# A change to a kernel

A Trainium2 kernel in raw Bass. Each change is traced through the code before it is run; then its result is given, and at the end why.

## The inputs

From the reference program:

~~~python
kernel_name = 'mk_conv_seq_d4_conv_nchw64_r4_9de1a8'
~~~

The reference program's inputs, by name, type and shape:

~~~text
x: float32 [8, 16, 64, 64]
L0_conv_ln_w: float32 [16]
L0_conv_ln_b: float32 [16]
L0_conv_w01: float32 [16, 1, 1, 7]
L0_conv_b01: float32 [16]
L0_conv_w11: float32 [16, 1, 1, 11]
L0_conv_b11: float32 [16]
L0_conv_w21: float32 [16, 1, 1, 21]
L0_conv_b21: float32 [16]
L0_conv_w02: float32 [16, 1, 7, 1]
L0_conv_b02: float32 [16]
L0_conv_w12: float32 [16, 1, 11, 1]
L0_conv_b12: float32 [16]
L0_conv_w22: float32 [16, 1, 21, 1]
L0_conv_b22: float32 [16]
L0_conv_proj_w: float32 [16, 16]
L0_conv_proj_b: float32 [16]
L1_conv_gauss_kernel: float32 [9, 9]
L1_conv_w1: float32 [16, 32]
L1_conv_b1: float32 [32]
L1_conv_w2: float32 [32, 1]
L1_conv_b2: float32 [1]
L2_conv_shift1: float32 [1, 16, 1, 1]
L2_conv_shift2: float32 [1, 16, 1, 1]
L2_conv_weight: float32 [16, 16, 3, 3]
L2_conv_w1: float32 [1, 16, 1, 1]
L2_conv_gamma: float32 [16]
L2_conv_beta: float32 [16]
L2_conv_running_mean: float32 [16]
L2_conv_running_var: float32 [16]
L3_conv_gauss_kernel: float32 [9, 9]
L3_conv_w1: float32 [16, 32]
L3_conv_b1: float32 [32]
L3_conv_w2: float32 [32, 1]
L3_conv_b2: float32 [1]
~~~

## The kernel

This version passes the check below. Parts that the changes do not touch are left out, as marked.

~~~python
from contextlib import ExitStack
import numpy as np
import concourse.bass as bass
from concourse import mybir
F32 = mybir.dt.float32
ALU = mybir.AluOpType
ACT = mybir.ActivationFunctionType
P = 128
B, C, H, W = 8, 16, 64, 64
HEADS = 8
CP = C // HEADS
PIX = H * W
BANK = 512
ROWS = BANK // W
CHUNKS = PIX // BANK
PXT = PIX // P
KW = (21, 11, 7)
# ... lines 18 to 20 left out
R = KG // 2
BLK = 8
PADDED = H + 2 * R
CB = W // BLK
# ... lines 25 to 27 left out
HALF = B // 2
OFF_BAND = -1e34
LN_EPS = 1e-5
L2_EPS_SQ = 1e-24
NORM_EPS = 1e-5
VECS = ["ln_w", "ln_b", "proj_b", "shift1", "shift2", "gamma", "beta", "mean", "var", "w1",
        "g1_b1", "g1_b2", "g3_b1", "g3_b2"]
VEC = {name: i for i, name in enumerate(VECS)}
def spread(ap, shape):
    return ap.broadcast_to(list(shape))
def build(nc, d, out):
    keep = ExitStack()
    with keep:
        def sb(stack, name, shape):
            return stack.enter_context(nc.sbuf_tensor(name, shape, F32))
        def sem(name):
            return keep.enter_context(nc.semaphore(name))
        ident = sb(keep, "ident", [P, P])
        vec = sb(keep, "vec", [P, len(VECS)])
        ones = sb(keep, "ones", [P, 1])
        pad_a = sb(keep, "pad_a", [P, PADDED, PADDED])
        pad_b = sb(keep, "pad_b", [P, PADDED, PADDED])
        ps = keep.enter_context(nc.psum_tensor("ps", [P, 8, BANK], F32))
        zeroed = sem("zeroed")
        with ExitStack() as l0:
# ... lines 53 to 70 stand in the diff
            blur(nc, sem, lambda n, s: sb(g, "g1_" + n, s), "g1", d, ident, vec, ps, pad_a, pad_a, None)
        with ExitStack() as c:
# ... lines 73 to 79 stand in the diff
    tpart = sb("tpart", [P, len(KW), 2, HEADS, W])
    nb = len(KW) * C + 1
    bias_lhs = sb("bias_lhs", [nb, 2])
    bias_rhs = sb("bias_rhs", [nb, C])
    xc = sb("xc", [P, PIX])
    sq = sb("sq", [P, PIX])
    var = sb("var", [P, PXT * B])
    std = sb("std", [P, PXT * B])
    rstd = sb("rstd", [P, PXT, B])
    wide = sb("wide", [P, PXT, CP, B, HEADS])
    x_in = [sem(f"x_in{j}") for j in range(4)]
    centre_in = sem("centre_in")
# ... lines 92 to 97 left out
    toep_sum = sem("toep_sum")
# ... lines 99 to 102 left out
    rstd_wide = [sem(f"rstd_wide{cp}") for cp in range(CP)]
# ... lines 104 to 110 left out
    with nc.Block() as block:
        @block.sync
        def _(sp):
            xv = d["x"].rearrange("b (n cp) h w -> cp b n (h w)", cp=CP)
            sp.dma_start(centre[:], d["centre"]).then_inc(centre_in, 16)
            for j in range(4):
                cols = slice(j * PIX // 4, (j + 1) * PIX // 4)
                for cp in range(CP):
                    sp.dma_start(x0[64 * cp:64 * cp + 64, cols],
                                 xv[cp].rearrange("b n f -> (b n) f")[:, cols]).then_inc(x_in[j], 16)
            for t in range(2):
                for k in range(len(KW)):
                    for cp in range(CP):
                        start = ((t * len(KW) + k) * C + cp) * BAND
                        windows = bass.AP(tensor=d["taps"].tensor, offset=start,
                                          ap=[[1, W], [CP * BAND, HEADS], [1, W]])
                        sp.dma_start(tpart[64 * cp:64 * cp + 64, k, t], windows).then_inc(toep_in, 16)
        @block.gpsimd
        def _(pool):
# ... lines 130 to 141 stand in the diff
            for j in range(CHUNKS):
                if j % 2 == 0:
                    pe.wait_ge(x_in[j // 2], 32)
                pe.matmul(ps[:, j, :], centre[:], x0[:, j * BANK:(j + 1) * BANK],
                          start=True, stop=True).then_inc(centred, 1)
            pe.wait_ge(const_in, 16 * CONSTS)
            pe.wait_ge(xc_copied, 5)
            for t in range(2):
                mm = pe.matmul(ps[:, 4, C * t:C * t + C], spread(bias_lhs[:, t:t + 1], [nb, P]),
                               bias_rhs[:], start=True, stop=True)
            mm.then_inc(bias_mm, 1)
            pe.wait_ge(squared, CHUNKS)
            pe.wait_ge(xc_copied, CHUNKS)
            for t in range(PXT):
                mm = pe.matmul(ps[:, 7, B * t:B * t + B], sq[:, P * t:P * t + P], meansel[:],
                               start=True, stop=True)
            mm.then_inc(var_mm, 1)
            pe.wait_ge(bias_read, 4)
            for t in range(PXT):
                if t % 4 == 0:
                    for cp in range(CP):
                        pe.wait_ge(rstd_wide[cp], t // 4 + 1)
                tr = pe.transpose(ps[:, t // 4, P * (t % 4):P * (t % 4) + P],
                                  wide[:, t].rearrange("p c b n -> p (c b n)"), ident[:])
                if t % 4 == 3:
                    tr.then_inc(rstd_spread, 1)
            for g in range(CHUNKS):
                pe.wait_ge(normed, g + 1)
                for hh in range(ROWS):
                    h = ROWS * g + hh
                    for cp in range(CP):
                        mm = pe.matmul(ps[64 * cp:64 * cp + 64, g, 64 * hh:64 * hh + 64],
                                       sq[:, W * h:W * h + W], ident[:, 64 * cp:64 * cp + 64],
                                       start=True, stop=True)
                mm.then_inc(turned, 1)
            cols = sq[:].rearrange("p (h w) -> p w h", w=W)
            for g in range(CHUNKS):
# ... lines 179 to 182 left out
                for ww in range(ROWS):
                    w = ROWS * g + ww
                    for cp in range(CP):
                        mm = pe.matmul(ps[64 * cp:64 * cp + 64, g, 64 * ww:64 * ww + 64],
                                       cols[:, w, :], ident[:, 64 * cp:64 * cp + 64],
                                       start=True, stop=True)
                mm.then_inc(turned, 1)
        def turned_out(lay, g):
            return lay[:].rearrange("p n b h -> p h b n")[:, ROWS * g:ROWS * g + ROWS]
        def turned_in(g):
            return ps[:, g, :].rearrange("p (h b n) -> p h b n", h=ROWS, b=B)
        def widen(copy, j, cp):
            tiles = slice(4 * j, 4 * j + 4)
            copy(wide[:, tiles, cp], spread(rstd[:, tiles, :].unsqueeze(3), [P, 4, B, HEADS]))\
                .then_inc(rstd_wide[cp], 1)
# ... lines 198 to 204 stand in the diff
                act.wait_ge(xc_copied, j + 1)
                act.activation(sq[:, j * BANK:(j + 1) * BANK], xc[:, j * BANK:(j + 1) * BANK], ACT.Square).then_inc(squared, 1)
            act.wait_ge(eps_added, 1)
            act.activation(std[:], var[:], ACT.Sqrt).then_inc(rooted, 1)
            act.wait_ge(rstd_ready, 1)
            for j in range(CHUNKS):
                widen(act.copy, j, 1)
            for j in range(CHUNKS):
                act.wait_ge(scaled, j + 1)
                act.activation(sq[:, j * BANK:(j + 1) * BANK], xc[:, j * BANK:(j + 1) * BANK],
                               ACT.Identity, bias=vec[:, VEC["ln_b"]:VEC["ln_b"] + 1],
                               scale=vec[:, VEC["ln_w"]:VEC["ln_w"] + 1]).then_inc(normed, 1)
            for lay, base in ((xrow, 0), (xcol, CHUNKS)):
                for g in range(1, CHUNKS, 2):
                    act.wait_ge(turned, base + g + 1)
                    act.copy(turned_out(lay, g), turned_in(g)).then_inc(evac_s, 1)
        @block.vector
        def _(dve):
# ... lines 223 to 226 left out
            for t in range(2):
                for cp in range(CP):
                    src = ps[64 * cp:64 * cp + 64, 4, C * t:C * t + C].rearrange("p (n c) -> p c n", c=CP)
                    dve.tensor_copy(beta[64 * cp:64 * cp + 64, t, :], src[:, cp, :]).then_inc(bias_read, 1)
            dve.wait_ge(var_mm, 1)
            dve.tensor_scalar(var[:], ps[:, 7, 0:PXT * B], LN_EPS, None, ALU.add).then_inc(eps_added, 1)
            dve.wait_ge(rooted, 1)
            dve.reciprocal(rstd[:].rearrange("p t b -> p (t b)"), std[:]).then_inc(rstd_ready, 1)
            dve.wait_ge(rstd_ready, 1)
            for j in range(CHUNKS):
                widen(dve.tensor_copy, j, 0)
            for j in range(CHUNKS):
                dve.wait_ge(rstd_spread, j + 1)
                dve.tensor_tensor(xc[:, j * BANK:(j + 1) * BANK], xc[:, j * BANK:(j + 1) * BANK],
                                  ps[:, j, :], ALU.mult).then_inc(scaled, 1)
            for lay, base in ((xrow, 0), (xcol, CHUNKS)):
# ... lines 243 to 275 stand in the diff
    exped = sem("exped")
    z_mm = sem("z_mm")
    rz_ready = sem("rz_ready")
    rz_spread = sem("rz_spread")
# ... lines 280 to 507 stand in the diff
    turned = sem("o_turned")
    copied_v = sem("o_copied_v")
    copied_s = sem("o_copied_s")
    projected = sem("o_projected")
    added = sem("o_added")
    bias2_ready = sem("o_bias2")
    planes = attn[:].rearrange("p b n h -> p h (b n)")
    def copied(eng, g):
        eng.wait_ge(copied_v if g % 2 == 0 else copied_s, g // 2 + 1)
    with nc.Block() as block:
        @block.tensor
        def _(pe):
            def project(g):
                copied(pe, g)
                pe.matmul(ps[:, g, :], projblk[:], img[:, BANK * g:BANK * g + BANK],
                          start=True, stop=True).then_inc(projected, 1)
            for g in range(CHUNKS):
                for hh in range(ROWS):
                    for cp in range(CP):
                        mm = pe.matmul(ps[64 * cp:64 * cp + 64, g, W * hh:W * hh + W],
                                       planes[:, ROWS * g + hh], ident[:, 64 * cp:64 * cp + 64],
                                       start=True, stop=True)
                mm.then_inc(turned, 1)
                if g > 0:
                    project(g - 1)
            project(CHUNKS - 1)
        @block.scalar
        def _(act):
            for g in range(1, CHUNKS, 2):
                act.wait_ge(turned, g + 1)
                act.copy(img[:, BANK * g:BANK * g + BANK], ps[:, g, :]).then_inc(copied_s, 1)
        @block.vector
        def _(dve):
            pb = vec[:, VEC["proj_b"]:VEC["proj_b"] + 1]
            dve.tensor_tensor(bias2[:], pb, pb, ALU.add).then_inc(bias2_ready, 1)
            dve.wait_ge(bias2_ready, 1)
            def add(g):
                dve.wait_ge(projected, g + 1)
                dve.scalar_tensor_tensor(
                    out=pad[:, R + ROWS * g:R + ROWS * g + ROWS, R:R + W],
                    in0=ps[:, g, :].rearrange("p (h w) -> p h w", w=W), scalar=bias2[:, 0:1],
                    in1=x0[:, BANK * g:BANK * g + BANK].rearrange("p (h w) -> p h w", w=W),
                    op0=ALU.add, op1=ALU.add).then_inc(added, 1)
            for g in range(0, CHUNKS, 2):
                dve.wait_ge(turned, g + 1)
                dve.tensor_copy(img[:, BANK * g:BANK * g + BANK], ps[:, g, :]).then_inc(copied_v, 1)
                if g > 0:
                    add(g - 2)
                    add(g - 1)
            add(CHUNKS - 2)
            add(CHUNKS - 1)
def blur(nc, sem_, sb, tag, d, ident, vec, ps, pad, normed_to, out):
    def sem(name):
        return sem_(f"{tag}_{name}")
# ... lines 562 to 573 left out
    rz = sb("rzb", [P, 4, HALF])
# ... lines 575 to 596 left out
    rz_ready = sem("rz_ready")
# ... lines 598 to 605 left out
    O_BANK, NT_BANK, XT_BANK, MLP_BANK = 4, 5, 6, 7
    def is0(r):
        return isinstance(r, int) and r == 0
    def pe_hidden(pe, r, i):
# ... lines 610 to 616 left out
        rows = bass.ds(BLK * r + R, BLK)
        pe.matmul(ps[:, MLP_BANK, :], w1[:, i, :], pad[:, rows, R:R + W],
                  start=True, stop=True).then_inc(hid_mm, 1)
    def pe_ks(pe, r):
        pe.wait_ge(hid_out, 2 * r + 2)
        for k in range(4):
            for i in range(2):
                px = hid[i][:, 2 * k:2 * k + 2].rearrange("p t r c -> p (t r c)")
                mm = pe.matmul(ps[:, MLP_BANK, B * k + HALF * i:B * k + HALF * i + HALF], px, w2[:],
                               start=True, stop=True)
        mm.then_inc(ks_mm, 1)
    def pe_xt(pe, g, s, k):
        bank = (XT_BANK, MLP_BANK)[k]
# ... lines 630 to 752 left out
        flat = scl[s][:].rearrange("p k b -> p (k b)")
# ... lines 754 to 769 left out
        shape = [P, 2, CB, BLK * BLK]
# ... lines 771 to 780 left out
        for cp in range(CP):
# ... lines 782 to 787 left out
        rows = pad[:, bass.ds(BLK * r + R, BLK), R:R + W].rearrange("p r (k c) -> p r k c", c=BLK)
# ... lines 789 to 811 left out
        def __init__(self, r):
            self.main, self.lag, self.lag2 = r < RB, 0 < r <= RB, r > 1
            self.next, self.after_next = r + 1 < RB, r + 2 < RB
# ... lines 815 to 824 left out
        def _(sp):
            for t, name in ((w1, "w1"), (w2, "w2"), (gband, "gband")):
                sp.dma_start(t[:], d[f"{tag}_{name}"]).then_inc(loaded, 16)
            sp.dma_start(gmask[:], d["gmask"]).then_inc(loaded, 16)
            sp.dma_start(perm[:], d["perm"]).then_inc(loaded, 16)
            if out is not None:
                for j in range(4):
                    sp.wait_ge(finished, j + 1)
                    cols = slice(j * PIX // 4, (j + 1) * PIX // 4)
                    for cp in range(CP):
                        sp.dma_start(out[cp][:, cols], result[64 * cp:64 * cp + 64, cols]).then_inc(stored, 16)
                sp.wait_ge(stored, 16 * 4 * CP)
        @block.gpsimd
        def _(pool):
            def stage(g, s):
                if not (isinstance(g, int) and g < 2):
                    pool.wait_ge(xt_mm, 2 * (g - 1))
                for odd in range(2):
                    cols = pad[:, bass.ds(BLK * g, BLK), BLK * odd:BLK * odd + W]
                    ins = pool.tensor_copy(tile[s][:].rearrange("p (k o) r c -> p o k r c", o=2)[:, odd],
                                           cols.rearrange("p r (k c) -> p k r c", c=QC))
                ins.then_inc(staged, 1)
            stage(0, 0)
            for s in range(2):
                pool.memset(xt[s][:, :, :, C:2 * C], 0.0).then_inc(const_ready, 1)
            pool.wait_ge(const_ready, 2)
            for s in range(2):
                pool.memset(xt[s][:, :, :, C:C + 1], 1.0).then_inc(const_ready, 1)
            stage(1, 1)
            with pool.Fori(0, 3) as i:
                for p in range(2):
                    stage(2 * i + 2 + p, p)
            stage(RB, 0)
        @block.tensor
        def _(pe):
            pe.wait_ge(loaded, 80)
            pe_hidden(pe, 0, 0)
            pe_xt(pe, 0, 0, 0)
            pe_hidden(pe, 0, 1)
            pe_ks(pe, 0)
            pe_xt(pe, 0, 0, 1)
            pe_hidden(pe, 1, 0)
            pe_hidden(pe, 1, 1)
            pe.wait_ge(const_ready, 4)
            pe_spread(pe, 0, 0, 0)
            pe_spread(pe, 0, 0, 1)
            rows_of(pe, pe_row)
        @block.scalar
        def _(act):
            act_hidden(act, 0, 0)
            act_xt(act, 0, 0, 0)
            act_hidden(act, 0, 1)
            act_xt(act, 0, 0, 1)
            act_hidden(act, 1, 0)
            act_hidden(act, 1, 1)
            rows_of(act, act_row)
            act.wait_ge(tail, 2)
            act.activation(std[:, 1:2], std[:, 0:1], ACT.Sqrt).then_inc(rooted, 1)
# ... lines 883 to 906 left out
def binconv(nc, sem_, sb, d, vec, ps, pad, pad_to):
    def sem(name):
        return sem_("c_" + name)
    T = 9
# ... lines 911 to 927 left out
    conv_mm = sem("conv_mm")
# ... lines 929 to 931 left out
    col = lambda name: vec[:, VEC[name]:VEC[name] + 1]
# ... lines 933 to 935 left out
    with nc.Block() as block:
        @block.sync
        def _(sp):
            for t, name in ((raw, "c_weight"), (w1row, "c_w1row"), (onehot, "onehot"), (valid, "valid")):
                sp.dma_start(t[:], d[name]).then_inc(loaded, 16)
        @block.tensor
        def _(pe):
            pe.wait_ge(prep, 6)
            k = 0
            for i, w in enumerate((wb, wb1)):
                for t in range(T):
                    mm = pe.matmul(ps[0:T, 7, 0:P], sh[:, i, t, :], w[:, t, :],
# ... lines 948 to 952 left out
            for g in range(CHUNKS):
                bank = g % 4
                if g >= 4:
                    pe.wait_ge(affine, g - 3)
                for t in range(T):
                    dh, dw = t // 3 - 1, t % 3 - 1
                    rows = pad[:, R + ROWS * g + dh:R + ROWS * g + dh + ROWS, R + dw:R + dw + W]
# ... lines 960 to 963 left out
        def _(act):
            act.wait_ge(prep, 5)
            act.activation(bn[:, 1:2], bn[:, 0:1], ACT.Sqrt).then_inc(rooted, 1)
            act.wait_ge(prep, 12)
            for g in range(CHUNKS):
                act.wait_ge(conv_mm, g + 1)
                if g >= 2:
                    act.wait_ge(clipped, g - 1)
                act.activation(lin[g % 2][:].rearrange("p r w -> p (r w)"), ps[:, g % 4, :], ACT.Identity,
                               bias=bn[:, 3:4], scale=bn[:, 2:3]).then_inc(affine, 1)
        @block.vector
        def _(dve):
# ... lines 976 to 983 left out
            dve.tensor_scalar(bn[:, 0:1], col("var"), NORM_EPS, None, ALU.add).then_inc(prep, 1)
            scale_rows(dve, wb1, 2).then_inc(prep, 1)
            dve.wait_ge(prep, 6)
            dve.tensor_tensor(wsum[:], wb[:], wb1[:], ALU.add).then_inc(prep, 1)
            dve.wait_ge(prep, 7)
            dve.tensor_scalar(wsum[:].rearrange("p t m -> p (t m)"), wsum[:].rearrange("p t m -> p (t m)"),
                              -1.0, None, ALU.mult).then_inc(prep, 1)
            dve.wait_ge(const_mm, 1)
            dve.tensor_copy(const[:], ps[0:T, 7, 0:P]).then_inc(const_out, 1)
            dve.wait_ge(rooted, 1)
            dve.reciprocal(bn[:, 0:1], bn[:, 1:2]).then_inc(prep, 1)
            dve.wait_ge(prep, 9)
            dve.tensor_tensor(bn[:, 2:3], bn[:, 0:1], col("gamma"), ALU.mult).then_inc(prep, 1)
            dve.wait_ge(prep, 10)
            dve.tensor_tensor(bn[:, 3:4], bn[:, 2:3], col("mean"), ALU.mult).then_inc(prep, 1)
            dve.wait_ge(prep, 11)
            dve.tensor_tensor(bn[:, 3:4], col("beta"), bn[:, 3:4], ALU.subtract).then_inc(prep, 1)
            for g in range(CHUNKS):
                dve.wait_ge(affine, g + 1)
                rows = lambda t: t[:, R + ROWS * g:R + ROWS * g + ROWS, R:R + W]
                dve.tensor_tensor(lin[g % 2][:], lin[g % 2][:], rows(pad), ALU.add).then_inc(resid, 1)
                dve.wait_ge(resid, g + 1)
                dve.tensor_scalar(rows(pad_to), lin[g % 2][:], 1.0, -1.0, ALU.min, ALU.max).then_inc(clipped, 1)
def shape_constants():
    ident = np.eye(P, dtype=np.float32)
# ... lines 1009 to 1026 left out
def lay_out(i):
    a, (u, v, inside) = shape_constants()
    part = np.arange(P)
# ... lines 1030 to 1033 left out
    vec = np.zeros((P, len(VECS)), np.float32)
    for name, src in (("ln_w", "L0_conv_ln_w"), ("ln_b", "L0_conv_ln_b"), ("proj_b", "L0_conv_proj_b"),
                      ("shift1", "L2_conv_shift1"), ("shift2", "L2_conv_shift2"),
                      ("gamma", "L2_conv_gamma"), ("beta", "L2_conv_beta"),
                      ("mean", "L2_conv_running_mean"), ("var", "L2_conv_running_var"),
                      ("w1", "L2_conv_w1")):
        vec[:, VEC[name]] = f[src].reshape(C)[chan]
    for tag, lay in (("g1", "L1_conv_"), ("g3", "L3_conv_")):
# ... lines 1042 to 1047 left out
        w2[part, part // HIDDEN] = f[lay + "w2"][part % HIDDEN, 0]
        a[tag + "_w2"] = w2
        g = np.zeros((P, 2, BLK * BLK), np.float32)
        g[inside] = f[lay + "gauss_kernel"][u[inside], v[inside]]
        a[tag + "_gband"] = g
    a["vec"] = vec
    taps = np.zeros((2, len(KW), C, BAND), np.float32)
    for t in range(2):
        for k, width in enumerate(KW):
            first = W - 1 - width // 2
            taps[t, k, :, first:first + width] = f[f"L0_conv_w{2 - k}{t + 1}"].reshape(C, width)
    a["taps"] = taps
    one = np.ones(1, np.float32)
    a["bias_lhs"] = np.stack([np.concatenate([f["L0_conv_b" + k + str(t)] for k in "210"] + [one])
# ... lines 1062 to 1074 stand in the diff
    a["c_weight"] = cw.reshape(P, 9 * P)
    a["c_w1row"] = np.repeat(f["L2_conv_w1"].reshape(1, C)[:, chan], P, axis=0)
    return {k: np.ascontiguousarray(x) for k, x in a.items()}
def kernel(**inputs):
    import concourse.bacc as bacc
    from concourse.bass_utils import run_bass_kernel_spmd
    arrays = lay_out(inputs)
    nc = bacc.Bacc("TRN2", target_bir_lowering=False, num_devices=1)
    d = {k: nc.dram_tensor(f"in_{k}", x.shape, F32, kind="ExternalInput").ap() for k, x in arrays.items()}
    out = nc.dram_tensor("out", (B, C, H, W), F32, kind="ExternalOutput").ap()
    planes = out.rearrange("b (n cp) h w -> cp b n (h w)", cp=CP)
    build(nc, d, [planes[cp].rearrange("b n f -> (b n) f") for cp in range(CP)])
    r = run_bass_kernel_spmd(nc, [{f"in_{k}": x for k, x in arrays.items()}], core_ids=[0])
    return r.results[0]["out"]
~~~

## The check

Each version is built for the chip and then run in the instruction-level simulator with its race detector on. The run must end, and the outputs must be finite and agree with the reference within bounds. A version can fail by a data race, a semaphore race, a deadlock, NaN or inf, wrong values, a read of memory that it has not written, or a refusal by the build. The simulator fills memory that was never written with NaN and refuses most reads of bytes that still belong to an earlier tile.

## Change 1, to the kernel above

~~~diff
--- before.py
+++ after.py
@@ -53,18 +53,24 @@
             x0 = sb(l0, "x0", [P, PIX])
             xrow = sb(l0, "xrow", [P, HEADS, B, H])
             xcol = sb(l0, "xcol", [P, HEADS, B, W])
-            toep = sb(l0, "toep", [P, 2, HEADS, W])
-            ptab = sb(l0, "ptab", [P, HEADS, HEADS, CP])
+            toep = sb(l0, "toep", [P, 2, HEADS, P])
+            projnb = sb(l0, "projnb", [P, P])
+            rn = sb(l0, "rn", [P, HEADS * 16])
             beta = sb(l0, "beta_o", [P, 2, HEADS])
             projblk = sb(l0, "projblk", [P, P])
             const_in = sem("const_in")
             with ExitStack() as ln:
                 l0_norm(nc, sem, lambda n, s: sb(ln, n, s), d, ident, vec, ones, pad_a, pad_b, ps, x0,
-                        xrow, xcol, toep, ptab, beta, projblk, const_in, zeroed)
+                        xrow, xcol, toep, projnb, beta, projblk, const_in, zeroed)
+            o1c = sb(l0, "o1c", [P, HEADS, B, W])
+            o2r = sb(l0, "o2r", [P, HEADS, B, H])
+            with ExitStack() as cv:
+                l0_conv(nc, sem, lambda n, s: sb(cv, n, s), ident, ones, ps, xrow, xcol, toep, projnb,
+                        beta, o1c, o2r, rn)
             attn = sb(l0, "attn", [P, B, HEADS, H])
             with ExitStack() as hd:
-                l0_heads(nc, sem, lambda n, s: sb(hd, n, s), ident, ones, ps,
-                         xrow, xcol, toep, ptab, beta, attn)
+                l0_attention(nc, sem, lambda n, s: sb(hd, n, s), ident, ones, ps,
+                             xrow, o1c, xcol, o2r, rn, attn)
             with ExitStack() as fin:
                 l0_out(nc, sem, lambda n, s: sb(fin, n, s), ident, vec, ps, x0, attn, projblk, pad_a)
         with ExitStack() as g:
@@ -73,7 +79,7 @@
             binconv(nc, sem, lambda n, s: sb(c, n, s), d, vec, ps, pad_a, pad_b)
         with ExitStack() as g:
             blur(nc, sem, lambda n, s: sb(g, "g3_" + n, s), "g3", d, ident, vec, ps, pad_b, None, out)
-def l0_norm(nc, sem, sb, d, ident, vec, ones, pad_a, pad_b, ps, x0, xrow, xcol, toep, ptab, beta,
+def l0_norm(nc, sem, sb, d, ident, vec, ones, pad_a, pad_b, ps, x0, xrow, xcol, toep, projnb, beta,
             projblk, const_in, zeroed):
     centre = sb("centre", [P, P])
     meansel = sb("meansel", [P, B])
@@ -130,12 +136,17 @@
             pool.memset(ones[:], 1.0).then_inc(zeroed, 1)
             pool.memset(pad_a[:], 0.0).then_inc(zeroed, 1)
             pool.memset(pad_b[:], 0.0).then_inc(zeroed, 1)
-            flat = lambda k: tpart[:, k].rearrange("p t n w -> p (t n) w")
+            flat = lambda k: tpart[:, k].rearrange("p t n w -> p (t n w)")
+            pool.memset(toep[:], 0.0).then_inc(zeroed, 1)
             pool.wait_ge(toep_in, 16 * 2 * len(KW) * CP)
             pool.tensor_tensor(flat(0), flat(0), flat(1), ALU.add).then_inc(toep_sum, 1)
             pool.wait_ge(toep_sum, 1)
-            pool.tensor_tensor(toep[:].rearrange("p t n w -> p (t n) w")[:, :, ::-1], flat(0), flat(2), ALU.add)\
-                .then_inc(toep_sum, 1)
+            pool.wait_ge(zeroed, 4)
+            for cp in range(CP):
+                part = slice(64 * cp, 64 * cp + 64)
+                rows = lambda k: tpart[part, k].rearrange("p t n w -> p (t n) w")
+                pool.tensor_tensor(toep[part, :, :, part].rearrange("p t n w -> p (t n) w")[:, :, ::-1],
+                                   rows(0), rows(2), ALU.add).then_inc(toep_sum, 1)
         @block.tensor
         def _(pe):
             pe.wait_ge(centre_in, 16)
@@ -198,7 +209,7 @@
         @block.scalar
         def _(act):
             for t, name in ((meansel, "meansel"), (ident, "ident"), (vec, "vec"), (bias_lhs, "bias_lhs"),
-                            (bias_rhs, "bias_rhs"), (ptab, "ptab"), (projblk, "projblk")):
+                            (bias_rhs, "bias_rhs"), (projnb, "projnb"), (projblk, "projblk")):
                 act.dma_start(t[:], d[name]).then_inc(const_in, 16)
             act.wait_ge(const_in, 16 * CONSTS)
             for j in range(CHUNKS):
@@ -243,33 +254,142 @@
                 for g in range(0, CHUNKS, 2):
                     dve.wait_ge(turned, base + g + 1)
                     dve.tensor_copy(turned_out(lay, g), turned_in(g)).then_inc(evac_v, 1)
-def l0_heads(nc, sem, sb, ident, ones, ps, xrow, xcol, toep, ptab, beta, attn):
-    wts = [sb(f"wts{t}", [P, HEADS, CP, W]) for t in range(2)]
-    o1r = [sb(f"o1r{s}", [P, B, H]) for s in range(2)]
-    o2c = [sb(f"o2c{s}", [P, B, W]) for s in range(2)]
-    o1c = sb("o1c", [P, B, W])
-    o2r = sb("o2r", [P, B, H])
+def l0_conv(nc, sem, sb, ident, ones, ps, xrow, xcol, toep, projnb, beta, o1c, o2r, rn):
+    img = [sb(f"conv_img{t}", [P, H, W]) for t in range(2)]
     sqs = sb("sqs", [P, 4, BANK])
-    nsq = sb("nsq", [P, 16])
-    half = sb("half", [P, 16])
-    rn = sb("rn", [P, 16])
-    q1 = sb("q1", [P, B, H])
-    k1 = sb("k1", [P, B, H])
-    q2 = sb("q2", [P, B, W])
-    k2 = sb("k2", [P, B, W])
-    e = [sb(f"e{t}", [P, B, H]) for t in range(2)]
-    rz = sb("rz", [P, 8])
-    wts_ready = sem("wts_ready")
+    nsq = sb("nsq", [P, HEADS * 16])
+    root = sb("root", [P, HEADS * 16])
+    lay = (xrow, xcol)
     conv_mm = sem("conv_mm")
-    conv_out = sem("conv_out")
-    tr_mm = sem("tr_mm")
-    o1c_ready = sem("o1c_ready")
-    o2r_ready = sem("o2r_ready")
-    sq_ready = sem("sq_ready")
+    conv_v = sem("conv_v")
+    conv_s = sem("conv_s")
+    turn_mm = sem("turn_mm")
+    turn_v = sem("turn_v")
+    turn_s = sem("turn_s")
+    proj_mm = sem("proj_mm")
+    proj_out = sem("proj_out")
+    sq_v = sem("sq_v")
+    sq_s = sem("sq_s")
     nsq_mm = sem("nsq_mm")
     nsq_ready = sem("nsq_ready")
-    half_ready = sem("half_ready")
+    norm_ready = sem("norm_ready")
     rn_ready = sem("rn_ready")
+    JOBS = 2 * CHUNKS
+    TENSORS = ((xrow, 1, 0, 0), (o1c, 2, 0, 1), (xcol, 3, 1, 0), (o2r, 0, 1, 1))
+    NORM_BANK = 7
+    def wait_evacuated(eng, j, on_v, on_s):
+        eng.wait_ge(on_v, j // 2 + 1)
+        if j > 0:
+            eng.wait_ge(on_s, (j + 1) // 2)
+    def square_by(i, m):
+        return sq_v if i == 3 and m % 2 == 1 else sq_s
+    def squares_before(i, m):
+        return m // 2 + 1 if square_by(i, m) is sq_v else HEADS * i + (m // 2 + 1 if i == 3 else m + 1)
+    with nc.Block() as block:
+        @block.tensor
+        def _(pe):
+            def norms(i, m):
+                pe.wait_ge(square_by(i, m), squares_before(i, m))
+                for k in range(4):
+                    col = 16 * m + 4 * TENSORS[i][1] + k
+                    mm = pe.matmul(ps[:, NORM_BANK, col:col + 1], sqs[:, m % 4, P * k:P * k + P],
+                                   ones[:], start=True, stop=True)
+                mm.then_inc(nsq_mm, 1)
+            for j in range(JOBS):
+                t, n = divmod(j, HEADS)
+                if j >= 4:
+                    wait_evacuated(pe, j - 4, conv_v, conv_s)
+                pe.matmul(ps[:, j % 4, :], toep[:, t, n, :], lay[t][:, n].rearrange("p b h -> p (b h)"),
+                          start=True, stop=True).then_inc(conv_mm, 1)
+            for j in range(JOBS):
+                t, g = divmod(j, CHUNKS)
+                if g == 0:
+                    wait_evacuated(pe, (t + 1) * HEADS - 1, conv_v, conv_s)
+                if j < 4:
+                    wait_evacuated(pe, JOBS - 4 + j, conv_v, conv_s)
+                else:
+                    wait_evacuated(pe, j - 4, turn_v, turn_s)
+                planes = lay[t][:].rearrange("p n b h -> p h (n b)")
+                for hh in range(ROWS):
+                    for cp in range(CP):
+                        lo, hi = 64 * cp, 64 * cp + 64
+                        mm = pe.matmul(ps[lo:hi, j % 4, 64 * hh:64 * hh + 64], planes[lo:hi, ROWS * g + hh],
+                                       ident[lo:hi, lo:hi], start=True, stop=True)
+                mm.then_inc(turn_mm, 1)
+            for i, (_, _, t, inner) in enumerate(TENSORS):
+                planes = img[t][:] if inner == 0 else img[t][:].rearrange("p h w -> p w h")
+                for g in range(CHUNKS):
+                    j = CHUNKS * i + g
+                    if j < 4:
+                        wait_evacuated(pe, JOBS - 4 + j, turn_v, turn_s)
+                    else:
+                        pe.wait_ge(proj_out, j - 3)
+                    if i == 0 and g == 4:
+                        wait_evacuated(pe, JOBS - 1, turn_v, turn_s)
+                    for hh in range(ROWS):
+                        for cp in range(CP):
+                            mm = pe.matmul(ps[64 * cp:64 * cp + 64, j % 4, 64 * hh:64 * hh + 64],
+                                           planes[:, ROWS * g + hh], projnb[:, 64 * cp:64 * cp + 64],
+                                           start=True, stop=True)
+                    mm.then_inc(proj_mm, 1)
+                    if i > 0:
+                        norms(i - 1, g)
+            for m in range(HEADS):
+                norms(3, m)
+        def evacuate(eng, copy, odd, on_conv, on_turn):
+            for j in range(odd, JOBS, 2):
+                t, n = divmod(j, HEADS)
+                eng.wait_ge(conv_mm, j + 1)
+                copy(lay[t][:, n].rearrange("p b h -> p (b h)"), ps[:, j % 4, :]).then_inc(on_conv, 1)
+            for j in range(odd, JOBS, 2):
+                t, g = divmod(j, CHUNKS)
+                eng.wait_ge(turn_mm, j + 1)
+                copy(img[t][:, ROWS * g:ROWS * g + ROWS, :].rearrange("p r c -> p (r c)"),
+                     ps[:, j % 4, :]).then_inc(on_turn, 1)
+        def wait_square(eng, i, m):
+            eng.wait_ge(proj_out, CHUNKS * (i + 1))
+            if HEADS * i + m >= 4:
+                eng.wait_ge(nsq_mm, HEADS * i + m - 3)
+        @block.scalar
+        def _(act):
+            evacuate(act, act.copy, 1, conv_s, turn_s)
+            for i in range(len(TENSORS)):
+                for m in range(HEADS):
+                    if square_by(i, m) is sq_s:
+                        wait_square(act, i, m)
+                        act.activation(sqs[:, m % 4, :], TENSORS[i][0][:, m].rearrange("p b h -> p (b h)"),
+                                       ACT.Square).then_inc(sq_s, 1)
+            act.wait_ge(nsq_ready, 1)
+            act.activation(root[:], nsq[:], ACT.Sqrt).then_inc(norm_ready, 1)
+        @block.vector
+        def _(dve):
+            evacuate(dve, dve.tensor_copy, 0, conv_v, turn_v)
+            for i, (dst, _, t, _) in enumerate(TENSORS):
+                for g in range(CHUNKS):
+                    dve.wait_ge(proj_mm, CHUNKS * i + g + 1)
+                    dve.tensor_tensor(dst[:, :, :, ROWS * g:ROWS * g + ROWS].rearrange("p m b h -> p h m b"),
+                                      ps[:, g % 4, :].rearrange("p (h m b) -> p h m b", h=ROWS, m=HEADS),
+                                      spread(beta[:, t, :].unsqueeze(1).unsqueeze(3), [P, ROWS, HEADS, B]),
+                                      ALU.add).then_inc(proj_out, 1)
+            for m in range(1, HEADS, 2):
+                wait_square(dve, 3, m)
+                src = o2r[:, m].rearrange("p b h -> p (b h)")
+                dve.tensor_tensor(sqs[:, m % 4, :], src, src, ALU.mult).then_inc(sq_v, 1)
+            dve.wait_ge(nsq_mm, 4 * HEADS)
+            dve.tensor_scalar(nsq[:], ps[:, NORM_BANK, 0:HEADS * 16], L2_EPS_SQ, None, ALU.max)\
+                .then_inc(nsq_ready, 1)
+            dve.wait_ge(norm_ready, 1)
+            dve.reciprocal(rn[:], root[:]).then_inc(rn_ready, 1)
+def l0_attention(nc, sem, sb, ident, ones, ps, o1r, o1c, o2c, o2r, rn, attn):
+    q1 = [sb(f"q1{s}", [P, B, H]) for s in range(2)]
+    q2 = [sb(f"q2{s}", [P, B, W]) for s in range(2)]
+    k1 = sb("k1", [P, B, H])
+    k2 = sb("k2", [P, B, W])
+    e = [[sb(f"e{s}{t}", [P, B, H]) for t in range(2)] for s in range(2)]
+    rz = sb("rz", [P, 8])
+    v1 = [sb(f"v1{s}", [P, B, W]) for s in range(2)]
+    v2 = [sb(f"v2{s}", [P, B, H]) for s in range(2)]
+    rnh = [sb(f"rnh{s}", [P, 16]) for s in range(2)]
     rn_spread = sem("rn_spread")
     unit = sem("unit")
     score_mm = sem("score_mm")
@@ -280,228 +400,157 @@
     prob = sem("prob")
     av_mm = sem("av_mm")
     attn_out = sem("attn_out")
+    rn_head = sem("rn_head")
+    v_head = sem("v_head")
     QUAD = [(64 * cp, 64 * cp + 64) for cp in range(CP)]
+    SCORE = (4, 5)
+    OUT = (7, 6)
     def wait_apart(eng, semaphore, value):
         eng.wait_ge(semaphore, value)
         eng.nop(nofuse=True)
-    def conv(pe, m, k):
-        t, n = divmod(k, HEADS)
-        if n == 0:
-            pe.wait_ge(wts_ready, 2 * m + t + 1)
-            if not (isinstance(m, int) and m == 0):
-                pe.wait_ge(conv_out, 2 * (m - 1) + t + 1)
-        src = (xrow, xcol)[t]
-        mm = pe.matmul(ps[:, t, :], wts[t][:, n].rearrange("p c w -> p (c w)"),
-                       src[:, n].rearrange("p b h -> p (b h)"), start=(n == 0), stop=(n == HEADS - 1))
-        if n == HEADS - 1:
-            mm.then_inc(conv_mm, 1)
-    def turn(pe, a, s):
-        if not (isinstance(a, int) and a == 0):
-            pe.wait_ge(exped, 2 * a)
-        wait_apart(pe, conv_out, 2 * a + 2)
-        for first in range(2):
-            for b in range(B):
-                for i, (src, bank) in enumerate(((o1r[s], 2), (o2c[s], 3))):
-                    lo, hi = QUAD[first ^ i]
-                    mm = pe.matmul(ps[lo:hi, bank, 64 * b:64 * b + 64], src[lo:hi, b, :],
-                                   ident[lo:hi, lo:hi], start=True, stop=True)
-                    if first == 1 and b == B - 1:
-                        mm.then_inc(tr_mm, 1)
-    def square_sums(pe, a):
-        if not (isinstance(a, int) and a == 0):
-            pe.wait_ge(prob, 2 * a)
+    def is0(m):
+        return isinstance(m, int) and m == 0
+    def head(lay, m):
+        return lay[:, bass.ds(m, 1)].rearrange("p o b h -> p (o b h)")
+    def spread_norms(pe, m, s):
+        pe.wait_ge(rn_head, m + 1)
         for t in range(4):
-            pe.wait_ge(sq_ready, 4 * a + t + 1)
+            if not is0(m):
+                pe.wait_ge(unit, 4 * (m - 1) + t + 1)
             for k in range(4):
-                mm = pe.matmul(ps[:, 4, 4 * t + k:4 * t + k + 1], sqs[:, t, P * k:P * k + P],
-                               ones[:], start=True, stop=True)
-        mm.then_inc(nsq_mm, 1)
-    def spread_norms(pe, a):
-        pe.wait_ge(rn_ready, a + 1)
-        if not (isinstance(a, int) and a == 0):
-            pe.wait_ge(attn_out, a)
-        for t in range(4):
-            for k in range(4):
-                tr = pe.transpose(ps[:, 4 + t, P * k:P * k + P],
-                                  spread(rn[:, 4 * t + k:4 * t + k + 1], [P, P]), ident[:])
+                tr = pe.transpose(ps[:, t, P * k:P * k + P],
+                                  spread(rnh[s][:, 4 * t + k:4 * t + k + 1], [P, P]), ident[:])
             tr.then_inc(rn_spread, 1)
-    def scores(pe, a):
-        for t, (q, k) in enumerate(((q1, k1), (q2, k2))):
-            pe.wait_ge(unit, 4 * a + 2 * t + 2)
-            if t == 0:
-                pe.wait_ge(o1c_ready, a + 1)
-                pe.wait_ge(o2r_ready, a + 1)
+    def scores(pe, m, s):
+        for t, (q, k) in enumerate(((q1[s], k1), (q2[s], k2))):
+            pe.wait_ge(unit, 4 * m + 2 * t + 2)
+            if not is0(m):
+                pe.wait_ge(prob, 2 * (m - 1) + t + 1)
             for b in range(B):
                 for lo, hi in QUAD:
-                    mm = pe.matmul(ps[lo:hi, 2 + t, 64 * b:64 * b + 64], k[:, b, :], q[:, b, :],
+                    mm = pe.matmul(ps[lo:hi, SCORE[t], 64 * b:64 * b + 64], k[:, b, :], q[:, b, :],
                                    start=True, stop=True)
             mm.then_inc(score_mm, 1)
-    def z_sums(pe, a):
-        pe.wait_ge(exped, 2 * a + 2)
+    def z_sums(pe, m, s):
+        pe.wait_ge(exped, 2 * m + 2)
         for t in range(2):
             for k in range(4):
-                mm = pe.matmul(ps[:, 2, 4 * t + k:4 * t + k + 1],
-                               e[t][0:64, 2 * k:2 * k + 2, :].rearrange("p b i -> p (b i)"),
+                mm = pe.matmul(ps[:, SCORE[0], 4 * t + k:4 * t + k + 1],
+                               e[s][t][0:64, 2 * k:2 * k + 2, :].rearrange("p b i -> p (b i)"),
                                ones[0:64, :], start=True, stop=True)
         mm.then_inc(z_mm, 1)
-    def spread_z(pe, a):
-        pe.wait_ge(rz_ready, a + 1)
+    def spread_z(pe, m):
+        pe.wait_ge(rz_ready, m + 1)
         for t in range(2):
             for k in range(4):
-                tr = pe.transpose(ps[:, 4 + t, P * k:P * k + P],
+                tr = pe.transpose(ps[:, SCORE[t], P * k:P * k + P],
                                   spread(rz[:, 4 * t + k:4 * t + k + 1], [P, P]), ident[:])
             tr.then_inc(rz_spread, 1)
-    def outputs(pe, a):
-        wait_apart(pe, prob, 2 * a + 2)
+    def outputs(pe, m, s):
+        wait_apart(pe, v_head, 2 * m + 2)
+        wait_apart(pe, prob, 2 * m + 2)
+        if not is0(m):
+            wait_apart(pe, attn_out, m)
         for first in range(2):
             for b0 in range(B // 2):
                 steps = []
-                for i, (b, bank) in enumerate(((b0, 7), (b0 + 4, 6))):
+                for i, (b, bank) in enumerate(((b0, OUT[0]), (b0 + 4, OUT[1]))):
                     lo, hi = QUAD[first ^ i]
                     o = ps[lo:hi, bank, 64 * b0:64 * b0 + 64]
-                    steps.append([(o, o1c[lo:hi, b, :], e[0][lo:hi, b, :]),
-                                  (o, e[1][lo:hi, b, :], o2r[lo:hi, b, :]),
-                                  (o, q2[lo:hi, b, :], ident[lo:hi, lo:hi])])
+                    steps.append([(o, v1[s][lo:hi, b, :], e[s][0][lo:hi, b, :]),
+                                  (o, e[s][1][lo:hi, b, :], v2[s][lo:hi, b, :]),
+                                  (o, q2[s][lo:hi, b, :], ident[lo:hi, lo:hi])])
                 for k in range(3):
                     for st in steps:
                         mm = pe.matmul(*st[k], start=(k == 0), stop=(k == 2))
         mm.then_inc(av_mm, 1)
-    def pe_head(pe, m, s, conv_on, attn_on):
-        a = m - 1
-        k = 0
-        def some(n):
-            nonlocal k
-            if conv_on:
-                for _ in range(n):
-                    conv(pe, m, k)
-                    k += 1
-        some(1)
-        for step, n in ((lambda: turn(pe, a, 1 - s), 3), (lambda: square_sums(pe, a), 4),
-                        (lambda: spread_norms(pe, a), 3), (lambda: scores(pe, a), 2),
-                        (lambda: z_sums(pe, a), 1), (lambda: spread_z(pe, a), 2),
-                        (lambda: outputs(pe, a), 0)):
-            if attn_on:
-                step()
-            some(n)
-    def act_head(act, m, s, conv_on, attn_on):
-        a = m - 1
-        def square(t, src):
-            act.activation(sqs[:, t, :], src[:].rearrange("p b h -> p (b h)"), ACT.Square).then_inc(sq_ready, 1)
-        def conv_evac(t):
-            act.wait_ge(conv_mm, 2 * m + t + 1)
-            dst = (o1r, o2c)[t][s]
-            if not (isinstance(m, int) and m < 2):
-                act.wait_ge(tr_mm, 2 * (m - 1))
-            act.activation(dst[:].rearrange("p b h -> p (b h)"), ps[:, t, :], ACT.Identity,
-                           bias=beta[:, t, bass.ds(m, 1)], scale=1.0).then_inc(conv_out, 1)
-        if attn_on:
-            act.wait_ge(tr_mm, 2 * a + 2)
-            if not (isinstance(a, int) and a == 0):
-                act.wait_ge(av_mm, a)
-            act.activation(o2r[:].rearrange("p b h -> p (b h)"), ps[:, 3, :], ACT.Identity)\
-                .then_inc(o2r_ready, 1)
-            act.wait_ge(conv_out, 2 * a + 2)
-            if not (isinstance(a, int) and a == 0):
-                act.wait_ge(nsq_mm, a)
-            act.wait_ge(o2r_ready, a + 1)
-            square(0, o2r)
-            square(1, o1r[1 - s])
-            act.wait_ge(o1c_ready, a + 1)
-            square(2, o1c)
-            square(3, o2c[1 - s])
-        if conv_on:
-            conv_evac(0)
-        if attn_on:
+    def pe_head(pe, m, s, do):
+        if do.main:
+            scores(pe, m, s)
+        if do.lag:
+            outputs(pe, m - 1, 1 - s)
+        if do.main:
+            z_sums(pe, m, s)
+        if do.next:
+            spread_norms(pe, m + 1, 1 - s)
+        if do.main:
+            spread_z(pe, m)
+    def act_head(act, m, s, do):
+        if not do.main:
+            return
+        for t in range(2):
+            act.wait_ge(score_mm, 2 * m + t + 1)
+            if t == 0 and not (isinstance(m, int) and m < 2):
+                act.wait_ge(av_mm, m - 1)
+            act.activation(e[s][t][:].rearrange("p b h -> p (b h)"), ps[:, SCORE[t], :], ACT.Exp)                .then_inc(exped, 1)
+    def normalise(dve, m, s):
+        for t, (dst, src) in enumerate(((q1[s], o2r), (k1, o1r), (q2[s], o1c), (k2, o2c))):
+            dve.wait_ge(rn_spread, 4 * m + t + 1)
+            if t == 0 and not (isinstance(m, int) and m < 2):
+                dve.wait_ge(attn_out, m - 1)
+            dve.tensor_tensor(dst[:].rearrange("p b h -> p (b h)"), head(src, m), ps[:, t, :],
+                              ALU.mult).then_inc(unit, 1)
+    def add_q1(dve, m, s):
+        dve.wait_ge(av_mm, m + 1)
+        for i, bank in enumerate(OUT):
+            ins = dve.tensor_tensor(attn[:, 4 * i:4 * i + 4, bass.ds(m, 1), :].rearrange("p b o h -> p b (o h)"),
+                                    ps[:, bank, 0:256].rearrange("p (b h) -> p b h", b=4),
+                                    q1[s][:, 4 * i:4 * i + 4, :], ALU.add)
+        ins.then_inc(attn_out, 1)
+    def dve_head(dve, m, s, do):
+        if do.lag:
+            add_q1(dve, m - 1, 1 - s)
+        if do.main:
+            dve.wait_ge(z_mm, m + 1)
+            dve.reciprocal(rz[:], ps[:, SCORE[0], 0:8]).then_inc(rz_ready, 1)
+        if do.next:
+            normalise(dve, m + 1, 1 - s)
+        if do.main:
             for t in range(2):
-                act.wait_ge(score_mm, 2 * a + t + 1)
-                if t == 0 and not (isinstance(a, int) and a == 0):
-                    act.wait_ge(av_mm, a)
-                act.activation(e[t][:].rearrange("p b h -> p (b h)"), ps[:, 2 + t, :], ACT.Exp)\
-                    .then_inc(exped, 1)
-        if conv_on:
-            conv_evac(1)
-    def dve_head(dve, a, s):
-        first = isinstance(a, int) and a == 0
-        dve.wait_ge(tr_mm, 2 * a + 2)
-        if not first:
-            dve.wait_ge(av_mm, a)
-        dve.tensor_copy(o1c[:].rearrange("p b h -> p (b h)"), ps[:, 2, :]).then_inc(o1c_ready, 1)
-        dve.wait_ge(nsq_mm, a + 1)
-        if not first:
-            dve.wait_ge(rn_ready, a)
-        dve.tensor_scalar(nsq[:], ps[:, 4, 0:16], L2_EPS_SQ, None, ALU.max).then_inc(nsq_ready, 1)
-        dve.wait_ge(o1c_ready, a + 1)
-        for t, (dst, src) in enumerate(((q1, o2r), (k1, o1r[s]), (q2, o1c), (k2, o2c[s]))):
-            dve.wait_ge(rn_spread, 4 * a + t + 1)
-            if t == 0:
-                dve.wait_ge(o2r_ready, a + 1)
-            dve.tensor_tensor(dst[:].rearrange("p b h -> p (b h)"), src[:].rearrange("p b h -> p (b h)"),
-                              ps[:, 4 + t, :], ALU.mult).then_inc(unit, 1)
-        dve.wait_ge(z_mm, a + 1)
-        dve.reciprocal(rz[:], ps[:, 2, 0:8]).then_inc(rz_ready, 1)
-        for t in range(2):
-            dve.wait_ge(rz_spread, 2 * a + t + 1)
-            ev = e[t][:].rearrange("p b h -> p (b h)")
-            dve.tensor_tensor(ev, ev, ps[:, 4 + t, :], ALU.mult).then_inc(prob, 1)
-        dve.wait_ge(av_mm, a + 1)
-        for i, bank in enumerate((7, 6)):
-            ins = dve.tensor_tensor(attn[:, 4 * i:4 * i + 4, bass.ds(a, 1), :].rearrange("p b o h -> p b (o h)"),
-                                    ps[:, bank, 0:256].rearrange("p (b h) -> p b h", b=4),
-                                    q1[:, 4 * i:4 * i + 4, :], ALU.add)
-        ins.then_inc(attn_out, 1)
-    def pool_weights(pool, m, t):
-        if not (isinstance(m, int) and m == 0):
-            wait_apart(pool, conv_mm, 2 * (m - 1) + t + 1)
-        shape = [P, HEADS, CP, W]
-        pool.tensor_tensor(wts[t][:], spread(toep[:, t].unsqueeze(2), shape),
-                           spread(ptab[:, :, bass.ds(m, 1), :].rearrange("p n o c -> p n (o c)").unsqueeze(3), shape),
-                           ALU.mult).then_inc(wts_ready, 1)
-    def pool_head(pool, m, build_on, attn_on):
-        a = m - 1
-        if attn_on:
-            pool.wait_ge(nsq_ready, a + 1)
-            if not (isinstance(a, int) and a == 0):
-                pool.wait_ge(rn_spread, 4 * a)
-            pool.tensor_tensor(rn[:], nsq[:], half[:], ALU.pow).then_inc(rn_ready, 1)
-        if build_on:
-            pool_weights(pool, m + 1, 0)
-            pool_weights(pool, m + 1, 1)
+                dve.wait_ge(rz_spread, 2 * m + t + 1)
+                ev = e[s][t][:].rearrange("p b h -> p (b h)")
+                dve.tensor_tensor(ev, ev, ps[:, SCORE[t], :], ALU.mult).then_inc(prob, 1)
+    def pool_norms(pool, m, s):
+        if not (isinstance(m, int) and m < 2):
+            pool.wait_ge(rn_spread, 4 * (m - 1))
+        pool.tensor_copy(rnh[s][:], rn[:, bass.ds(16 * m, 16)]).then_inc(rn_head, 1)
+    def pool_values(pool, m, s):
+        if not (isinstance(m, int) and m < 2):
+            pool.wait_ge(av_mm, m - 1)
+        for dst, src in ((v1[s], o1c), (v2[s], o2r)):
+            pool.tensor_copy(dst[:].rearrange("p b h -> p (b h)"), head(src, m)).then_inc(v_head, 1)
+    def pool_head(pool, m, s, do):
+        if do.next:
+            pool_norms(pool, m + 1, 1 - s)
+        if do.main:
+            pool_values(pool, m, s)
+    class Head:
+        def __init__(self, m):
+            self.main, self.lag, self.next = m < HEADS, m > 0, m + 1 < HEADS
+    def heads_of(eng, head_steps):
+        for m in range(2):
+            head_steps(eng, m, m, Head(m))
+        with eng.Fori(0, 2) as i:
+            for p in range(2):
+                head_steps(eng, 2 * i + 2 + p, p, Head(2))
+        for m in range(HEADS - 2, HEADS + 1):
+            head_steps(eng, m, m % 2, Head(m))
     with nc.Block() as block:
         @block.tensor
         def _(pe):
-            pe_head(pe, 0, 0, True, False)
-            pe_head(pe, 1, 1, True, True)
-            with pe.Fori(0, 3) as i:
-                for p in range(2):
-                    pe_head(pe, 2 * i + 2 + p, p, True, True)
-            pe_head(pe, HEADS, 0, False, True)
+            spread_norms(pe, 0, 0)
+            heads_of(pe, pe_head)
         @block.scalar
         def _(act):
-            act_head(act, 0, 0, True, False)
-            act_head(act, 1, 1, True, True)
-            with act.Fori(0, 3) as i:
-                for p in range(2):
-                    act_head(act, 2 * i + 2 + p, p, True, True)
-            act_head(act, HEADS, 0, False, True)
+            heads_of(act, act_head)
         @block.vector
         def _(dve):
-            dve_head(dve, 0, 0)
-            with dve.Fori(0, 3) as i:
-                for p in range(2):
-                    dve_head(dve, 2 * i + 1 + p, 1 - p)
-            dve_head(dve, HEADS - 1, 1)
+            normalise(dve, 0, 0)
+            heads_of(dve, dve_head)
         @block.gpsimd
         def _(pool):
-            pool.memset(half[:], -0.5).then_inc(half_ready, 1)
-            pool_weights(pool, 0, 0)
-            pool_weights(pool, 0, 1)
-            pool.wait_ge(half_ready, 1)
-            pool_head(pool, 0, True, False)
-            pool_head(pool, 1, True, True)
-            with pool.Fori(0, 5) as i:
-                pool_head(pool, i + 2, True, True)
-            pool_head(pool, HEADS - 1, False, True)
-            pool_head(pool, HEADS, False, True)
+            pool_norms(pool, 0, 0)
+            heads_of(pool, pool_head)
 def l0_out(nc, sem, sb, ident, vec, ps, x0, attn, projblk, pad):
     img = sb("img", [P, PIX])
     bias2 = sb("bias2", [P, 1])
@@ -1062,13 +1111,13 @@
                               for t in (1, 2)], 1)
     pw = f["L0_conv_proj_w"]
     a["bias_rhs"] = np.concatenate([pw.T] * 3 + [f["L0_conv_proj_b"][None]])
-    ptab = pw.reshape(HEADS, CP, HEADS, CP).transpose(3, 2, 0, 1)
-    a["ptab"] = np.repeat(ptab, 64, axis=0)
     same = plane_b[:, None] == plane_b[None, :]
     ii, oo = np.nonzero(same)
     blk = np.zeros((P, P), np.float32)
     blk[ii, oo] = pw[chan[oo], chan[ii]]
     a["projblk"] = blk
+    nb = lambda m: m.reshape(CP, B, HEADS, P).transpose(0, 2, 1, 3).reshape(P, P)
+    a["projnb"] = nb(nb(blk).T).T
     wt = f["L2_conv_weight"].reshape(C, C, 9)
     cw = np.zeros((P, 9, P), np.float32)
     cw[ii, :, oo] = wt[chan[oo], chan[ii]]
~~~

### Trace

1. The diff, hunk by hunk.
   - `build`: `toep` grows to `[P,2,HEADS,P]`; `ptab` gives way to `projnb`; `rn`, `o1c` and `o2r` are new; `l0_heads` splits into `l0_conv` and `l0_attention`.
   - `l0_norm` pool: `toep` is memset (`zeroed` 4), then two half-partition adds run (`toep_sum` 2 and 3). The constant list swaps one name.
   - `l0_conv`: convolution, turn and projection use banks 0 to 3, norms use bank 7. Semaphores are `conv_*`, `turn_*`, `proj_*`, `sq_*`, `nsq_*`, `norm_ready` and `rn_ready`.
   - `l0_attention`: norm spread on banks 0 to 3, scores on 4 and 5, outputs on 7 and 6, double-buffered `q1`, `q2`, `e`, `v1`, `v2`, `rnh`.
   - `lay_out`: `projnb` is added, `ptab` removed.

2. Does the block-diagonal `toep` get its zeros before its bands? The pool increments `zeroed` for `ones`, `pad_a`, `pad_b` and `toep`, so `pool.wait_ge(zeroed, 4)` covers the memset. The two adds touch partitions 0-63 with columns 0-63 and 64-127 with 64-127. The wait on `toep_sum` 1 covers `flat(0)`. The constant list still has seven names.

3. Is `projnb` in the right order? `nb` permutes rows (cp,b,n) to (cp,n,b). Applied to both axes, it gives input and output order (cp,n,b), matching planes `(n b)` and the evacuation `(h m b)`.

4. Convolution, j=0..15, bank j%4. Job 4 waits for evacuation 0: `conv_v>=1`. Job 7 waits for evacuation 3: `conv_v>=2`, `conv_s>=2`. Job 15 waits for evacuation 11: 6 and 6. The in-place copy into `lay[t][:, n]` follows `conv_mm>=j+1`, after its matmul has read. Counts close.

5. Turn, waits first. j=0 waits for convolution evacuations 7 and 12, j=8 for 15, j=5 for turn evacuation 1. Sources and banks are free in time.

6. Turn, array placement. The lines are `pe.matmul(ps[lo:hi, j % 4, 64 * hh:64 * hh + 64], planes[lo:hi, ROWS * g + hh], ident[lo:hi, lo:hi], ...)` under `for cp in range(CP)`. For j=0, hh=0, cp=0 the operands start at partition 0 with K=64, so row tile 0 writes bank 0, partitions 0-63. For cp=1 they start at partition 64, so row tile 64 writes bank 0, partitions 64-127. Can these be in flight together? By the Trainium skill's TensorE page the array tile follows the operand start partitions, and matmuls on distinct row groups run concurrently, starting about 4 ns apart. No wait separates the two. The pattern repeats for all 16 jobs, 8 pairs each, always in one bank.

7. Is that sharing allowed? The skill's PSUM page quotes the vendor: different row tiles cannot access the same bank at the same time, and software must keep them apart. Its measured two-row-tile error was for one bank × quadrant; here the quadrants differ (0,1 against 2,3), and the measured pairs of different engines on different quadrants ran clean. The two statements leave silicon uncertain, while the bank-level rule is broken.

8. Comparison with the other row-tiled groups. The removed `turn` wrote row tile `QUAD[first ^ i]` into bank 2 beside the other row tile into bank 3. `outputs` still pairs banks 7 and 6 that way, with `wait_apart` ahead of it. Both arrangements keep concurrent row tiles in different banks. The `l0_norm`, projection and `l0_out` turns use all 128 rows for both halves, hence one row tile. Only the new turn puts two row tiles into one bank back to back. This suspicion stays open and points to a bank conflict.

9. Projection. Job 0 waits for turn evacuation 12, so `img[0]` is complete; job 3 waits for 15, covering `img[1]`. Job 4 waits `proj_out>=1`, job 31 waits for 28. The first write to `xrow` follows `proj_mm>=1`, behind all turns, since PE matmuls complete in program order. The index views give `xrow` (cp w),m,b,h; `o1c` (cp h),m,b,w; `xcol` and `o2r` correspondingly. The operands have three free dims at most.

10. Squares and norms. For (0,0): `sq_s>=1`. For (2,7): `sq_s>=24`. For (3,1): `sq_v>=1`; for (3,6): `sq_s>=28`, and ACT makes 24+4=28. Slot reuse waits `nsq_mm>=8i+m-3`: (0,4) waits 1, (3,7) waits 28. Norm columns 16m+4c+k reach 127, and the read of bank 7 waits for 32. ACT and PE make no cycle, since `proj_out>=8(i+1)` comes from matmuls ahead of `norms(i,0)`.

11. Attention, m=0. `spread_norms(0)` fills banks 0-3, `normalise(0)` gives `unit` 4, and scores write banks 4 and 5. `z_sums` waits `exped>=2`, the reciprocal waits `z_mm>=1`, then `spread_norms(1)` waits `unit` 1 to 4. `normalise(1)` overwrites `k1` after `z_mm`, behind the scores that read it. `spread_z(0)` waits `rz_ready>=1`.

12. A middle trip, m=3. Scores wait `prob>=5` and 6. `outputs(2)` waits `v_head>=6`, `prob>=6`, `attn_out>=2`. ACT reuses `e[1]` after `av_mm>=2`; pool reuses `v1[1]` after `av_mm>=2` and `rnh[0]` (for head 4) after `rn_spread>=12`. Each covers the reader two heads back.

13. The last trips, m=6, 7, 8. Head 7 has no next; head 8 only does `outputs(7)`, waiting `v_head>=16`, `prob>=16`, `attn_out>=7`. `add_q1(7)` waits `av_mm>=8`. Totals meet, and no cycle appears.

14. Other fits. `l0_conv` adds 32 KiB of `conv_img`, 8 KiB of `sqs` and 32 KiB of `o1c`/`o2r`. Removal of `l0_norm`'s `xc`, `sq`, `wide` and `tpart` frees about 60 KiB. With `PADDED` near 72 the peak is about 175 KiB, far from the roughly 208 KiB usable. Pool touches no PSUM.

15. Weighing. Values, counts, layouts and initialisation close. The open item is the turn in `l0_conv`, where row tiles 0 and 64 write one bank concurrently with nothing between, on every schedule. The likeliest failure is a PSUM bank conflict. The doubt is whether the detector separates quadrants, in which case the different partitions close it and the version passes.

Verdict before the run: it fails with a data race (chance of passing: 46 in 100).

### Result

The version passed the check.

## Why change 1 passed

A near version failed with a data race:

~~~text
PsumBankConflict: PSUM bank conflict (core 0): DVE READ(ps) and the earlier PE WRITE(ps) both use PSUM bank 0, partitions 0-31, and nothing orders them: the earlier instruction is PE instruction #353 and engine DVE is only synchronized with PE instructions through #343.
Prior Instruction I-662 :  PE Matmult out=[dt.float32@ps_set+192:[[4096, 64], [1, 64]]] in=[dt.float32@ident_set:[[128, 64], [1, 64]], dt.float32@xrow_set+3:[[4096, 64], [64, 64]]] start_tensor_calc=True stop_tensor_calc=True tile_size=(64, 64) tile_position=(0, 0) 
[cut]
~~~

From that version to this one:

~~~diff
--- before.py
+++ after.py
@@ -306,5 +306,7 @@
                 if g == 0:
                     wait_evacuated(pe, (t + 1) * HEADS - 1, conv_v, conv_s)
-                if j >= 4:
+                if j < 4:
+                    wait_evacuated(pe, JOBS - 4 + j, conv_v, conv_s)
+                else:
                     wait_evacuated(pe, j - 4, turn_v, turn_s)
                 planes = lay[t][:].rearrange("p n b h -> p h (n b)")
@@ -485,4 +487,6 @@
         for t, (dst, src) in enumerate(((q1[s], o2r), (k1, o1r), (q2[s], o1c), (k2, o2c))):
             dve.wait_ge(rn_spread, 4 * m + t + 1)
+            if t == 0 and not (isinstance(m, int) and m < 2):
+                dve.wait_ge(attn_out, m - 1)
             dve.tensor_tensor(dst[:].rearrange("p b h -> p (b h)"), head(src, m), ps[:, t, :],
                               ALU.mult).then_inc(unit, 1)
~~~

The easiest break is at the hand-over from convolution to turn, which reuses banks 0 to 3. Convolution job 15 waits only for evacuation 11 (`conv_v` 6, `conv_s` 6), and at `g == 0` turn job 0 waits for evacuation 7 (4 and 4). Bank 0 was last written by convolution job 12, whose DVE copy is the seventh `conv_v`. The line `wait_evacuated(pe, JOBS - 4 + j, conv_v, conv_s)` asks for evacuation 12, so `conv_v>=7`. Jobs 1 to 3 likewise wait for 13 to 15.

The near version had only `if j >= 4:` there. Its message names a PE write at `ps_set+192` from `xrow_set+3`, which is turn job 0, hh=3, cp=0, in bank 0. The DVE read is the job 12 copy: `l0_norm` issues 8 + 2 + 32 + 32 + 256 = 330 matmuls and transposes, so #343 is convolution job 12, then come jobs 13 to 15 and six turn matmuls, and #353 is the seventh.

Two row tiles in one bank use different quadrants here. The message identifies bank and "partitions 0-31", and the PSUM page's measured row-tile error is for one bank × quadrant.

The added `attn_out` wait orders reuse of `q1[s]` after `add_q1` two heads back; its absence alone was not run.

On a chip. No chip run of this version is shown, and a pass in the simulator leaves that open.

The trace in hindsight. Step 8 and the weighing in step 15 went wrong; the facts in steps 6 and 7 hold. Step 8 says "Only the new turn puts two row tiles into one bank back to back" and that this "points to a bank conflict". It let the vendor's per-bank sentence outweigh the evidence in step 7, that the measured error was for one bank × quadrant, while `ps[lo:hi, ...]` with 64-partition halves never shares a quadrant. Its contrast, "Both arrangements keep concurrent row tiles in different banks", also overlooks a switch: in `outputs`, when `first` goes from 0 to 1, bank 7 passes from row tile 0 to row tile 64 with one matmul into bank 6 between them and no wait, as in the removed `turn`. The pass does not settle the vendor's sentence for silicon.

Step 5 counted the decisive waits correctly ("7 and 12") but did not mark them as the riskiest place. Step 12 visited `e`, `v1` and `rnh` but not the reuse of `q1[s]`, which `dve.wait_ge(attn_out, m - 1)` orders after the reads in `add_q1`.

To carry over. When a new phase reuses the PSUM banks of the one before, count for each first job the evacuation of the last earlier job on that same bank. For matmul pairs from different row tiles, compare the written quadrants as well as the bank before forecasting a conflict.
